# A change to a kernel

A Trainium2 kernel in raw Bass. Each change is traced through the code before it is run; then its result is given, and at the end why.

## The inputs

The reference program's inputs, by name, type and shape:

~~~text
x: float32 [4, 512, 256]
cond_1024: float32 [4, 256]
L0_cond_Wc: float32 [256, 1536]
L0_cond_bc: float32 [1536]
L0_cond_Wq: float32 [256, 256]
L0_cond_bq: float32 [256]
L0_cond_Wk: float32 [256, 256]
L0_cond_bk: float32 [256]
L0_cond_Wv: float32 [256, 256]
L0_cond_bv: float32 [256]
L0_cond_Wo: float32 [256, 256]
L0_cond_bo: float32 [256]
L0_cond_W1: float32 [256, 1024]
L0_cond_b1: float32 [1024]
L0_cond_W2: float32 [1024, 256]
L0_cond_b2: float32 [256]
L1_cond_Wm: float32 [256, 1536]
L1_cond_bm: float32 [1536]
L1_cond_Lam_re: float32 [64]
L1_cond_Lam_im: float32 [64]
L1_cond_B_re: float32 [64, 256]
L1_cond_B_im: float32 [64, 256]
L1_cond_C_re: float32 [256, 64]
L1_cond_C_im: float32 [256, 64]
L1_cond_D_diag: float32 [256]
L1_cond_log_step: float32 [64]
L1_cond_Wc: float32 [256, 512]
L1_cond_bc: float32 [512]
L1_cond_W1: float32 [256, 1024]
L1_cond_b1: float32 [1024]
L1_cond_W2: float32 [1024, 256]
L1_cond_b2: float32 [256]
L2_cond_norm1_g: float32 [256]
L2_cond_norm1_b: float32 [256]
L2_cond_Wq: float32 [256, 256]
L2_cond_Wk: float32 [256, 256]
L2_cond_Wv: float32 [256, 256]
L2_cond_Wo: float32 [256, 256]
L2_cond_norm2_g: float32 [256]
L2_cond_norm2_b: float32 [256]
L2_cond_W1: float32 [256, 1024]
L2_cond_W2: float32 [1024, 256]
L2_cond_ada_W: float32 [256, 1536]
L2_cond_ada_b: float32 [1536]
L3_cond_ln_g: float32 [256]
L3_cond_ln_b: float32 [256]
L3_cond_W1: float32 [256, 256]
L3_cond_b1: float32 [256]
L3_cond_W2: float32 [256, 8192]
L3_cond_b2: float32 [8192]
~~~

## The kernel

This version passes the check below. Parts that the changes do not touch are left out, as marked.

~~~python
from contextlib import ExitStack
import concourse.bass as bass
from concourse import mybir
F32 = mybir.dt.float32
BF16 = mybir.dt.bfloat16
I32 = mybir.dt.int32
ACT = mybir.ActivationFunctionType
ALU = mybir.AluOpType
AX = mybir.AxisListType
P = 128
B, T, D = 4, 512, 256
TT = T // P
DH = D // P
NH, HD = 16, 16
F = 1024
FM = F // P
# ... lines 17 to 29 left out
NG = 16
NSTEP = NG * 16
# ... lines 32 to 35 left out
def attention_schedule(rope):
    s = {}
    def put(n, *task):
        s.setdefault(n, []).append(task)
    for b in range(B):
# ... lines 41 to 46 left out
        for half in range(2):
            q, k = (-56 + 6 * half, -54 + 6 * half) if first else ((o - 12, o - 5), (o + 8, o + 14))[half]
            for at, c in ((q, "Q"), (k, "K")):
                put(at, c, b, half)
                if rope:
                    put(at + (0 if first else 4 if at == o - 12 else 3), "R" + c, b, half)
                put(at + (1 if first else 5), "S" + c, b, half)
                put(at + (1 if first else 20), "W" + c, b, half)
        for g in range(4):
            put((-52, -52, -46, -8)[g] if first else o + (18, 35, 50, 66)[g], "FILL", b, g)
        put(64 * b + 1, "V", b, 0)
# ... lines 58 to 63 stand in the diff
        put(16 * G + 18, "O", G, 0)
        put(16 * G + 19, "OSAVE", G, 0)
        put(16 * G + 23, "OLOAD", G, 0)
        if G % 2:
            put(16 * G + 27, "RCP", G // 2, 0)
            put(16 * G + 28, "RSAVE", G // 2, 0)
# ... lines 70 to 74 left out
def build(nc, A, out):
    misc = {}
    scheds = [attention_schedule(False), attention_schedule(True)]
    for a, sched in enumerate(scheds):
        for n in sorted(sched):
            for task in sched[n]:
                if task[0] in MISC_KINDS:
                    misc[(a,) + task] = sum(1 for k in misc if k[0] == a)
# ... lines 83 to 88 stand in the diff
            return nc.dram_tensor(name, shape, dt, kind="Internal").ap()
# ... lines 90 to 96 stand in the diff
        bias_bc = sb("bias_bc", [P, 4, D])
        ident = sb("ident", [P, P])
        rot = sb("rot", [P, P])
        rope = sb("rope", [P, 2, T])
        rows = sb("rows", [NROWS, P])
        col = sb("col", [P, NROWS])
# ... lines 103 to 107 left out
        mbias = sb("mbias", [96, 512])
        mcol = sb("mcol", [P, 2, 4, 96])
        mod = sb("mod", [P, 6, 2, 2, B])
        st6 = sb("st6", [P, TT, 6])
        mv = sb("mv", [P, TT, 2])
        ve = sb("ve", [P, TT])
# ... lines 114 to 124 stand in the diff
            ap = U[:, at[0]:at[0] + words]
            at[0] += words
            assert at[0] <= UW, at[0]
            return ap if dt == F32 else ap.bitcast(dt)
        QP = [take(1024, BF16).rearrange("p (j t) -> p j t", j=4) for _ in range(4)]
        KP = [take(1024, BF16).rearrange("p (j t) -> p j t", j=4) for _ in range(4)]
# ... lines 131 to 142 left out
        at[0] = 0
# ... lines 144 to 153 left out
        s5B = take(512).rearrange("p (a n) -> p a n", a=2)
        s5C = take(512).rearrange("p (a k n) -> p a k n", a=2, k=2)
        s5W = take(512).rearrange("p (a n) -> p a n", a=2)
        s5t = take(512).rearrange("p (a n) -> p a n", a=2)
        Wm0 = PH[:, :, :, :].rearrange("p a b t -> p (a b t)")[:, 0:3072].rearrange("p (k n) -> p k n", k=2)
        at[0] = 0
# ... lines 160 to 172 stand in the diff
        c4 = sb("c4", [B, D])
        c4s = sb("c4s", [B, 8])
        lnc = sb("lnc", [P, 2, 32])
        h3 = sb("h3", [P, 2, 32])
        b2row = [U[:, 8192 + 1024 * r:8192 + 1024 * (r + 1)] for r in range(2)]
        wrow = [U[:, 10240 + 1024 * r:10240 + 1024 * (r + 1)] for r in range(2)]
        modf = sb("modf", [P, 2, 2, B])
        czero, czero2 = sb("czero", [P, 1]), sb("czero2", [P, 1])
# ... lines 181 to 192 left out
        ld_mlp = [sem(f"ld_mlp{i}") for i in range(3)]
# ... lines 194 to 209 left out
        ln_stats, ln_rstd, ln_done = sem("ln_stats"), sem("ln_rstd"), sem("ln_done")
        class Chain:
            def __init__(self, eng, s):
                self.eng, self.s, self.n = eng, s, 0
# ... lines 214 to 217 left out
        def column(name, i):
            return col[:, ROWS[name][0] + i:ROWS[name][0] + i + 1]
        def batch(b):
            return x[:, TT * b:TT * (b + 1), :]
        def bank(i, n=512):
            return PS[:, i, 0:n]
        def tiles(part):
            return range(TT) if part is None else range(2 * part, 2 * part + 2)
        def norm_stats(v, link, k, b, waits, part=None):
# ... lines 227 to 237 left out
        def norm_rstd(pool, link, k):
            pool.wait_ge(ln_stats, k + 1)
            link(pool.tensor_tensor(rs[:, 0, :], ve[:, :], mhalf[:, :], ALU.pow))
            link(pool.tensor_tensor(rs[:, 1, :], rs[:, 0, :], rs[:, 0, :], ALU.mult))
            link(pool.tensor_tensor(rs[:, 1, :], rs[:, 1, :], ve[:, :], ALU.mult))
            link(pool.tensor_scalar(rs[:, 1, :], rs[:, 1, :], -0.5, 1.5, ALU.mult, ALU.add))
            pool.tensor_tensor(rs[:, 2, :], rs[:, 0, :], rs[:, 1, :], ALU.mult).then_inc(ln_rstd, 1)
        def norm_apply(v, k, b, waits, part=None):
# ... lines 246 to 251 left out
            if part != 0:
                ins.then_inc(ln_done, 1)
        def turn(pe, dst, half, src=None):
            for t in range(TT):
                s_ = xnorm[:, t, half * P:(half + 1) * P] if src is None else src(t)
# ... lines 257 to 291 left out
        def save_gates(sp, i):
            l = MOD_L[i]
            sp.wait_ge(mod_row, i + 1)
            sp.dma_start(d_gate[l, 0], mrow_f[32:32 + B, 0:D]).then_inc(gate_saved, 16)
            sp.dma_start(d_gate[l, 1], mrow_f[64:64 + B, D:2 * D]).then_inc(gate_saved, 16)
# ... lines 297 to 306 left out
        class Attention:
            def __init__(self, a, before):
                self.a, self.before, self.sched = a, before, scheds[a]
                n = f"a{a}_"
                self.st_full, self.st_read = sem(n + "st_full"), sem(n + "st_read")
                self.sm_full, self.sm_free = sem(n + "sm_full"), sem(n + "sm_free")
                self.pv_done, self.o_free = sem(n + "pv_done"), sem(n + "o_free")
                self.m_full, self.m_free = sem(n + "misc_full"), sem(n + "misc_free")
                self.split = [sem(n + f"split{i}") for i in range(2)]
                (self.saved, self.filled, self.mset, self.osaved, self.oloaded, self.sloaded, self.rsaved,
                 self.rloaded) = moved
                self.b0 = B * a
                self.rec, self.y = sem(n + "rec"), sem(n + "y")
                self.mlp = None
                self.xd = sem(n + "x_done")
                self.init = sem(n + "init")
                self.norm0 = 0 if a == 0 else 16
# ... lines 324 to 332 left out
            def lead(self):
                return self.tasks(-100, LEAD)
            def tail(self):
                return self.tasks(TAIL + 1, 1000)
            def pe_task(self, pe):
                def misc_done(ins):
                    ins.then_inc(self.m_full, 1)
                def task(kind, b, i):
# ... lines 341 to 379 left out
            def pe(self, pe):
                for s, n in self.before:
                    pe.wait_ge(s, n)
                for n in self.steps(self.pe_task(pe)):
# ... lines 384 to 404 left out
                    if n % 4 == 1 and 0 <= (n - 5) // 4 < NG * 4:
                        m = (n - 5) // 4
                        b, g, kt = m // 16, m // 4 % 4, m % 4
                        pe.wait_ge(self.st_read, 4 * m + 4)
# ... lines 409 to 416 left out
            def act_task(self, act):
                def task(kind, b, i):
                    if kind == "T":
# ... lines 420 to 425 left out
                        nc.scalar.activation(XN[:, b % 2, i, :], bank(7), ACT.Identity, bias=mod[:, m, 0, i, b:b + 1],
                                             scale=mod[:, m, 1, i, b:b + 1]).then_inc(self.m_free, 1)
                    elif kind in ("Q", "K"):
# ... lines 429 to 432 left out
                        if self.a == 0:
                            bias = bq16[:, i:i + 1] if kind == "Q" else column("L0_bk", i)
                            ins = nc.scalar.activation(o, bank(7), ACT.Identity, bias=bias,
                                                       scale=1.0 / HD if kind == "Q" else 1.0)
# ... lines 437 to 439 left out
                    elif kind == "V" and self.a == 1:
# ... lines 441 to 443 left out
                        nc.scalar.activation(Vt[:, 2 * i:2 * i + 2, :, 0:HD],
                                             bank(7).rearrange("p (t h c) -> p t h c", t=2, h=NH),
                                             ACT.Copy).then_inc(self.m_free, 1)
                    elif kind == "O":
# ... lines 448 to 450 left out
                        nc.scalar.activation(Osb[b % 2], bank(6), ACT.Copy).then_inc(self.o_free, 1)
                return task
            def act(self, act):
                for n in self.steps(self.act_task(act)):
                    if 0 <= n < NSTEP:
                        m, j = n // 4, n % 4
                        act.wait_ge(self.st_full, n + 1)
                        if j == 0 and m >= 2:
                            act.wait_ge(self.pv_done, m - 1)
                        nc.scalar.activation(PH[:, m % 2, j, :], bank(n % 2), ACT.Exp).then_inc(self.st_read, 1)
            def split_part(self, eng, link, kind, b, i, rest):
# ... lines 462 to 475 left out
                eng.tensor_tensor(d[:, 2, :], rest, d[:, 1, :], ALU.subtract).then_inc(self.split[i], 1)
            def dve_task(self, v, link):
                def task(kind, b, i):
# ... lines 479 to 500 left out
                    elif kind in ("RQ", "RK"):
# ... lines 502 to 505 left out
                        v.tensor_tensor(rt[k], bank(7), rope[:, 1, :], ALU.mult).then_inc(self.m_free, 1)
# ... lines 507 to 515 left out
                    elif kind == "NORM":
                        v.wait_ge(self.oloaded[b % 2], 32 * (self.b0 + b // 2 + 1))
                        v.wait_ge(self.rloaded[b % 2], 16 * (self.b0 + b // 2 + 1))
                        if b >= 2:
                            v.wait_ge(self.m_full, self.idx("PJ", b // 2 - 1, 1) + 1)
# ... lines 521 to 524 left out
                    elif kind == "PJ":
# ... lines 526 to 528 left out
                        if b:
                            v.wait_ge(self.xd, 2 * b + i - 1)
                        if b == B - 1:
                            v.wait_ge(self.mlp.xd, 1)
# ... lines 533 to 550 left out
                        v.tensor_reduce(mx[:, G % 2, c:c + 2], PS[:, 2 + (w - 1) % 4:4 + (w - 1) % 4, :],
                                        AX.X, ALU.max).then_inc(self.sm_free, 1)
            def pool_task(self, pool, link):
                def task(kind, b, i):
                    if kind == "LNS":
                        if i:
# ... lines 557 to 562 stand in the diff
                        if self.a == 0 and i == 0:
                            pool.wait_ge(ld_gate[0], 16)
                            pool.wait_ge(ln_done, self.norm0 + b + 1)
                            link(pool.tensor_tensor(gate_bias[:, :], gates[:, 0, 0, b, :], bias_bc[:, 1, :], ALU.mult))
                            for t in range(TT):
                                ins = pool.tensor_tensor(x[:, TT * b + t, :], x[:, TT * b + t, :], gate_bias[:, :], ALU.add)
                            link(ins)
                        pool.wait_ge(self.m_free, self.idx(kind, b, i) + 1)
                        xs = x[:, TT * b + 2 * i:TT * b + 2 * i + 2, :]
                        pool.tensor_tensor(xs, xs, tsc[:, 2 * i:2 * i + 2, :], ALU.add).then_inc(self.xd, 1)
                return task
            def pool(self, pool, link):
                for n in self.steps(self.pool_task(pool, link)):
                    pass
            def sync_task(self, sp):
                def task(kind, b, i):
# ... lines 579 to 582 left out
                    elif kind == "FILL":
                        g = i
                        sp.wait_ge(self.saved[g // 2], 32 * (self.b0 + b + 1))
                        if b:
                            sp.wait_ge(self.st_full, 64 * (b - 1) + 16 * (g + 1))
                        q = d_parts[self.a, 4 * b + 2 * (g // 2)]
                        k = d_parts[self.a, 4 * b + 2 * (g // 2) + 1]
                        for dst, src, plan in ((QP[g], q, ("000", "11", "2")), (KP[g], k, ("012", "01", "0"))):
                            slot = 0
                            for pieces in plan:
                                for c in pieces:
                                    s_ = src[64 * (g % 2):64 * (g % 2) + 64, int(c), :].rearrange(
                                        "(j d) t -> d j t", j=4)
                                    sp.dma_start(dst[16 * slot:16 * slot + 16, :, :], s_).then_inc(self.filled[g], 16)
# ... lines 597 to 620 left out
                    elif kind == "RLOAD":
                        sp.wait_ge(self.rsaved[b % 2], 16 * (self.b0 + b // 2 + 1))
                        sp.dma_start(Oden[b % 2], d_rec[self.a, b].unsqueeze(1).to_broadcast([8, HD, T])).then_inc(
                            self.rloaded[b % 2], 16)
                return task
        def share(lead, slot):
            return lead[len(lead) * slot // (2 * FM):len(lead) * (slot + 1) // (2 * FM)]
        class MLP:
            def __init__(self, l, before, xready, norm0, b1, func, bias_row, after, t_free):
                self.l, self.before, self.xready, self.norm0 = l, before, xready, norm0
                self.b1, self.func, self.bias_row, self.after, self.t_free = b1, func, bias_row, after, t_free
                n = f"m{l}_"
# ... lines 633 to 638 stand in the diff
                pe.wait_ge(ln_done, self.norm0 + b + 1)
                for s_, n in self.t_free(b):
                    pe.wait_ge(s_, n)
                if b:
                    pe.wait_ge(self.t_out, 2 * b)
                for half in range(2):
                    turn(pe, self.t_bank(b, half), half).then_inc(self.t_full, 1)
            def pe(self, pe, fill, lead):
                for s_, n in self.before:
                    pe.wait_ge(s_, n)
                if self.l != 1:
                    self.pe_transposes(pe, 0)
                pe.wait_ge(ld_mlp[self.l], 32)
                for b in range(B):
                    pe.wait_ge(self.t_out, 2 * b + 2)
                    for m in range(FM):
                        q = FM * b + m
                        if q >= 2:
                            pe.wait_ge(self.h_free, q - 1)
# ... lines 658 to 660 left out
                        ins.then_inc(self.h_full, 1)
# ... lines 662 to 668 left out
                    if b:
                        pe.wait_ge(self.acc_free, b)
                    else:
                        pe.wait_ge(self.t_out, 2)
                    for m in range(FM):
# ... lines 674 to 676 left out
                        pe.wait_ge(self.h_free, FM * b + m + 1)
# ... lines 678 to 680 left out
                    ins.then_inc(self.w2, 1)
                    if b + 1 < B:
                        fill(0, b)
            def act(self, act, fill, lead):
                for b in range(B):
                    for m in range(FM):
                        act.wait_ge(self.h_full, FM * b + m + 1)
                        if m == 0 and b:
                            act.wait_ge(self.w2, b)
                        bias = column(self.b1, m) if self.b1 else 0.0
                        nc.scalar.activation(H[:, m, :], bank(4 + (FM * b + m) % 2), self.func,
                                             bias=bias).then_inc(self.h_free, 1)
                        if b == B - 1:
                            for task in share(lead, m):
                                task()
                    fill(b)
                for m in range(FM):
                    for task in share(lead, FM + m):
                        task()
            def dve_norm(self, v, link, b):
                s_, n = self.xready
                norm_stats(v, link, self.norm0 + b, b, [(s_, n * (b + 1))])
                norm_apply(v, self.norm0 + b, b, [(self.t_full, 2 * b)] if b else
                           [(s5.t_full, 2 * B)] if self.l == 1 else [])
            def dve_modulate(self, v, b):
                if b >= 2:
                    v.wait_ge(self.h_full, FM * (b - 1))
                m = 2 * self.l + 1
                for half in range(2):
                    v.wait_ge(self.t_full, 2 * b + half + 1)
                    v.tensor_scalar(XN[:, b % 2, half, :], self.t_bank(b, half), mod[:, m, 1, half, b:b + 1],
                                    mod[:, m, 0, half, b:b + 1], ALU.mult, ALU.add).then_inc(self.t_out, 1)
            def dve(self, v, link, side, fill, lead):
                if self.l != 1:
                    self.dve_modulate(v, 0)
                for b in range(B):
# ... lines 717 to 720 left out
                    if b + 1 < B:
# ... lines 722 to 726 left out
                        if b == 0 and self.l != 1:
                            for t in self.after.tail():
                                if t[0] == "NORM":
                                    self.after.dve_task(v, link)(*t)
                        side(b)
# ... lines 732 to 738 stand in the diff
                        v.wait_ge(self.after.xd, B if self.l == 1 else 2 * (B - 1))
                    if b == 1 and self.l != 1:
                        v.wait_ge(self.after.xd, 2 * B)
                    v.tensor_tensor(tsc[:, :, :], PS[:, 0:TT, 0:D],
                                    gates[:, self.l % 2, 1, b:b + 1, :].to_broadcast([P, TT, D]),
                                    ALU.mult).then_inc(self.acc_free, 1)
# ... lines 745 to 748 left out
            def pool(self, pool, link, fill, lead):
                for b in range(B):
                    if b + 1 < B:
                        norm_rstd(pool, link, self.norm0 + b + 1)
                        fill(b)
                    else:
                        for task in lead:
                            task()
                    if self.bias_row is not None:
                        link(pool.tensor_tensor(gate_bias[:, :], gates[:, self.l % 2, 1, b, :],
                                                bias_bc[:, self.bias_row, :], ALU.mult))
                        pool.wait_ge(ln_done, self.norm0 + b + 1)
                        for t in range(TT):
                            ins = pool.tensor_tensor(x[:, TT * b + t, :], x[:, TT * b + t, :], gate_bias[:, :], ALU.add)
                        link(ins)
                    pool.wait_ge(self.acc_free, b + 1)
                    pool.tensor_tensor(batch(b), batch(b), tsc[:, :, :], ALU.add).then_inc(self.xd, 1)
                    if b == 0 and self.l != 1:
# ... lines 767 to 772 stand in the diff
                self.t_full, self.t_out = sem("s_t_full"), sem("s_t_out")
                self.bu_full, self.bu_free = sem("s_bu_full"), sem("s_bu_free")
                self.scan, self.yprod = sem("s_scan"), sem("s_yprod")
                self.c_full, self.acc_free, self.xd = sem("s_c_full"), sem("s_acc_free"), sem("s_x_done")
            def pe(self, pe):
                for s_, n in self.before:
                    pe.wait_ge(s_, n)
                def inputs(b):
                    pe.wait_ge(self.t_out, 2 * b + 2)
# ... lines 782 to 788 left out
                def outputs(b):
                    pe.wait_ge(self.yprod, b + 1)
                    if b:
                        pe.wait_ge(self.acc_free, b)
# ... lines 793 to 810 left out
            def pe_transposes(self, pe, b):
                pe.wait_ge(ln_done, self.norm0 + b + 1)
                if b:
                    pe.wait_ge(self.t_out, 2 * b)
                for half in range(2):
                    turn(pe, bank(6 + half), half).then_inc(self.t_full, 1)
            def dve_norm(self, v, link, b):
                    s_, n = self.xready
                    norm_stats(v, link, self.norm0 + b, b, [(s_, n * (b + 1))])
                    norm_apply(v, self.norm0 + b, b, [(self.t_full, 2 * b)] if b else [(mlp0.t_full, 2 * B)])
                    self.dve_modulate(v, b)
            def dve_modulate(self, v, b):
                    if b >= 3:
                        v.wait_ge(self.c_full, b - 2)
                    for half in range(2):
                        v.wait_ge(self.t_full, 2 * b + half + 1)
                        v.tensor_scalar(XS[b % 3][:, half, :], bank(6 + half), mod[:, 2, 1, half, b:b + 1],
                                        mod[:, 2, 0, half, b:b + 1], ALU.mult, ALU.add).then_inc(self.t_out, 1)
            def dve(self, v, link):
                def result(b):
                    v.wait_ge(self.c_full, b + 1)
                    if b == 0:
                        v.wait_ge(ld_gate[1], 16)
                        v.wait_ge(mlp0.xd, B)
                    else:
                        v.wait_ge(self.xd, b)
                    v.tensor_tensor(tsc[:, :, :], PS[:, 0:TT, 0:D],
                                    gates[:, 1, 0, b:b + 1, :].to_broadcast([P, TT, D]),
                                    ALU.mult).then_inc(self.acc_free, 1)
                for b in range(B):
# ... lines 841 to 848 left out
                    v.tensor_tensor(bu[1], bank(5), SS, ALU.mult).then_inc(self.bu_free, 1)
# ... lines 850 to 865 left out
            def pool(self, pool, link):
                def add(b):
                    pool.wait_ge(self.acc_free, b + 1)
                    pool.tensor_tensor(batch(b), batch(b), tsc[:, :, :], ALU.add).then_inc(self.xd, 1)
                for b in range(B):
                    if b + 2 < B:
                        norm_rstd(pool, link, self.norm0 + b + 2)
                    elif b + 2 == B:
                        norm_rstd(pool, link, mlp1.norm0)
                    pool.wait_ge(self.scan, b + 1)
                    if b >= 2:
                        pool.wait_ge(self.c_full, b - 1)
                    pool.tensor_tensor(ysc[b % 2][0], yst[b % 2], CC, ALU.mult)
                    pool.tensor_tensor(ysc[b % 2][1], yst[b % 2], SS, ALU.mult).then_inc(self.yprod, 1)
                    if b:
                        add(b - 1)
                add(B - 1)
# ... lines 883 to 1013 left out
        def mod_simple(v, link, i, m, s_shift, s_scale, g=None, b_=None):
# ... lines 1015 to 1029 left out
        def fill0_pe(pe, slot, b):
            i, W, C, nchunk = SETS[b]
            if slot < 2 and b == 0:
                tail_pe(pe, att0, mlp0, slot)
            if slot == 0:
                pe.wait_ge(mlp0.t_out, 2 * b + 4)
                mod_rows(pe, i, W, C, nchunk, [(ld_mid, 16 * 4)])
            elif slot == 2:
                if b == 0:
                    pe.wait_ge(att0.m_free, PJ0)
                mod_turn(pe, i, nchunk)
# ... lines 1041 to 1059 left out
        def s5_matrices_pe(pe):
            pe.wait_ge(s5_pre, 1)
            pe.wait_ge(mlp0.h_free, FM * B)
            for a in range(2):
                for k in range(DH):
                    pe.transpose(PS[:, 4, (2 * a + k) * P:(2 * a + k + 1) * P], s5W[:, a, k * P:(k + 1) * P], ident[:, :])
                    ins = pe.transpose(PS[:, 5, (2 * a + k) * P:(2 * a + k + 1) * P], s5C[:, a, k, :], ident[:, :])
            ins.then_inc(s5_tr, 1)
        def s5_matrices_dve(v):
            v.wait_ge(s5_tr, 1)
            v.tensor_copy(BT, bank(4).rearrange("p (a k n) -> p a k n", a=2, k=2))
            v.tensor_scalar(CT[:, 0, :], PS[:, 5, 0:D], c_(M2SG), None, ALU.mult)
            v.tensor_scalar(CT[:, 1, :], PS[:, 5, D:2 * D], -2.0, None, ALU.mult).then_inc(s5_ready, 1)
# ... lines 1073 to 1083 left out
        def fill1_pe(pe, slot, b):
            pe.wait_ge(mlp1.t_out, 2 * b + 4)
# ... lines 1086 to 1101 left out
        def fill1_act(act, b):
            if b == 1:
                for m in range(2):
                    act.wait_ge(l3_h, 1)
                    nc.scalar.activation(h3[:, m, 0:B], PS[:, 7, m * 32:m * 32 + B], ACT.Gelu,
                                         bias=column("L3_b1", m)).then_inc(l3_hg, 1)
        def cond_norm(v, link):
# ... lines 1109 to 1112 left out
            v.tensor_scalar(c4[:, :], c4[:, :], c4s[:, 6:7], c4s[:, 1:2], ALU.subtract, ALU.mult).then_inc(l3_ready, 1)
# ... lines 1114 to 1133 left out
        def nothing(*_):
# ... lines 1135 to 1138 left out
        class Low:
            def __init__(self, before, xready):
                self.before, self.xready = before, xready
            def pe(self, pe):
                for s_, n in self.before:
                    pe.wait_ge(s_, n)
# ... lines 1145 to 1152 left out
                for b in range(B):
# ... lines 1154 to 1156 left out
                    for half in range(2):
                        turn(pe, bank(6 + half), half,
                             lambda t: x[:, TT * b + t, half * P:(half + 1) * P]).then_inc(f_t, 1)
# ... lines 1160 to 1195 left out
            def act(self, act):
                for b in range(B):
                    for h in range(DH):
                        q = 2 * b + h
                        act.wait_ge(f_y, q + 1)
                        nc.scalar.activation(gT[b][:, h, :], bank(q % 4), ACT.Gelu).then_inc(f_yo, 1)
            def dve(self, v, link):
# ... lines 1203 to 1207 left out
                for b in range(B):
                    for half in range(2):
                        v.wait_ge(f_t, 2 * b + half + 1)
                        v.tensor_copy(xT[b][:, half, :], bank(6 + half)).then_inc(f_to, 1)
# ... lines 1212 to 1217 left out
                for b in range(B):
                    v.wait_ge(f_o, b + 1)
                    v.tensor_tensor(batch(b), batch(b), PS[:, 0:TT, 0:D], ALU.add).then_inc(f_oo, 1)
            def sync(self, sp):
                for b in range(B):
                    sp.wait_ge(f_oo, b + 1)
                    sp.dma_start(out[b].rearrange("(t p) d -> p t d", p=P), batch(b)).then_inc(out_done, 16)
# ... lines 1225 to 1238 stand in the diff
        att0.mlp, att1.mlp = mlp0, mlp2
        def calls(task, tasks):
            return [lambda t=t: task(*t) for t in tasks]
        block = ctx.enter_context(nc.Block())
        @block.tensor
        def _(pe):
            setup_pe(pe)
            for t in att0.lead():
                att0.pe_task(pe)(*t)
            att0.pe(pe)
            def s5_first():
                pe.wait_ge(mod_ready, 4)
# ... lines 1251 to 1257 stand in the diff
                pe.wait_ge(mlp1.t_out, 2 * B)
            mlp1.pe(pe, lambda slot, b: fill1_pe(pe, slot, b),
                    [att1_first] + calls(att1.pe_task(pe), att1.lead()))
            att1.pe(pe)
            mlp2.pe(pe, lambda slot, b: tail_pe(pe, att1, mlp2, slot) if slot < 2 and b == 0 else None, [])
            low.pe(pe)
        @block.scalar
        def _(act):
            act.dma_start(ident[:, :], A["const_ident"]).then_inc(ld_const, 16)
            act.dma_start(batch(0), A["x"][0].rearrange("(t p) d -> p t d", p=P)).then_inc(ld_x[0], 16)
# ... lines 1268 to 1270 left out
            for k, name in enumerate(("L0_cond_bv", "L0_cond_bo", "L0_cond_b2", "L1_cond_b2")):
                act.dma_start(bias_bc[:, k, :], A[name].partition_broadcast(P)).then_inc(ld_bias, 16)
# ... lines 1273 to 1285 left out
        def _(v):
            link = Chain(v, dve_c)
            setup_dve(v, link)
            lead = att0.lead()
# ... lines 1290 to 1294 left out
            mod_simple(v, link, 0, 1, SHIFT2, SCALE2)
            v.tensor_copy(czero2[:, :], czero[:, :]).then_inc(mods_set, 1)
            setup_columns(v, link)
            for t in lead[4:]:
                att0.dve_task(v, link)(*t)
            att0.dve(v, link)
# ... lines 1301 to 1308 stand in the diff
                att1.set_ones(v, link)
            mlp1.dve(v, link, lambda b: cond_norm(v, link) if b == 0 else None,
                     lambda b: fill1_dve(v, link, b), calls(att1.dve_task(v, link), att1.lead()[:4]) +
                     [att1_ones] + calls(att1.dve_task(v, link), att1.lead()[4:]))
            att1.dve(v, link)
            mlp2.dve(v, link, nothing, nothing, [])
            low.dve(v, link)
        @block.gpsimd
        def _(pool):
            link = Chain(pool, pool_c)
            att0.set_ones(pool, link)
            pool.wait_ge(att0.init, 1)
# ... lines 1321 to 1332 left out
        def _(sp):
# ... lines 1334 to 1343 left out
            for b in range(1, B):
                sp.dma_start(batch(b), A["x"][b].rearrange("(t p) d -> p t d", p=P)).then_inc(ld_x[b], 16)
            save_gates(sp, 0)
            load_gates(sp, 0)
            lead = [t for t in att0.tasks(-100, 1000)]
            for t in lead[:len(att0.lead())]:
                att0.sync_task(sp)(*t)
            sp.dma_start(W1[:, :, :], view(A["L0_cond_W1"])).then_inc(ld_mlp[0], 16)
            sp.dma_start(W2[:, :, :], view(A["L0_cond_W2"])).then_inc(ld_mlp[0], 16)
# ... lines 1353 to 1364 left out
            sp.wait_ge(att0.pv_done, 4 * NG)
# ... lines 1366 to 1369 left out
            sp.wait_ge(att0.m_free, PJ0)
# ... lines 1371 to 1377 left out
                                         ld_bc, 16)
            for k, name in enumerate(("L2_cond_Wq", "L2_cond_Wk", "L2_cond_Wv", "L2_cond_Wo")):
                sp.dma_start(WA[:, k], view(A[name])).then_inc(ld_wa, 16)
            save_gates(sp, 1)
            load_mbias(sp, A["L1_cond_bc"], 1)
            load_gates(sp, 1)
# ... lines 1384 to 1390 stand in the diff
            load_gates(sp, 2)
            w3, b3 = view(A["L3_cond_W2"]), A["L3_cond_b2"]
            def load_ring(r):
                for j in range(4):
                    c = slice(2048 * j + 1024 * r, 2048 * j + 1024 * (r + 1))
                    sp.dma_start(ring[j], w3[:, :, c]).then_inc(ld_ring[r], 16)
                    sp.dma_start(b2row[r][32 * j:32 * j + 32, :], b3[c].partition_broadcast(32)).then_inc(ld_b2[r], 16)
            sp.wait_ge(mlp1.t_full, 2)
            sp.wait_ge(s5.c_full, B)
# ... lines 1400 to 1408 left out
            for j in range(4):
                sp.dma_start(raw_a1[:, j], d_low[j].rearrange("b (h d r) -> d b h r", h=DH, r=RANK)).then_inc(ld_low, 16)
            lead = [t for t in att1.tasks(-100, 1000)]
            for t in lead[:len(att1.lead())]:
                att1.sync_task(sp)(*t)
            sp.wait_ge(mlp1.w2, B)
            sp.dma_start(W1[:, :, :], view(A["L2_cond_W1"])).then_inc(ld_mlp[2], 16)
            sp.dma_start(W2[:, :, :], view(A["L2_cond_W2"])).then_inc(ld_mlp[2], 16)
# ... lines 1417 to 1432 left out
def kernel(**inputs):
# ... lines 1434 to 1438 left out
    arrays, args = {}, {}
    for name, value in list(inputs.items()) + list(constants().items()):
        a = _np.ascontiguousarray(value)
        arrays[f"in_{name}_dram"] = a
        args[name] = nc.dram_tensor(f"in_{name}_dram", a.shape, _mybir.dt.from_np(a.dtype), kind="ExternalInput").ap()
# ... lines 1444 to 1447 left out
~~~

## The check

Each version is built for the chip and then run in the instruction-level simulator with its race detector on. The run must end, and the outputs must be finite and agree with the reference within bounds. A version can fail by a data race, a semaphore race, a deadlock, NaN or inf, wrong values, a read of memory that it has not written, or a refusal by the build. The simulator fills memory that was never written with NaN and refuses most reads of bytes that still belong to an earlier tile.

## Change 1, to the kernel above

~~~diff
--- before.py
+++ after.py
@@ -58,6 +58,7 @@
         put(64 * b + 4, "V", b, 1)
         put(64 * b + 91, "PJ", b, 0)
         put(64 * b + 94, "PJ", b, 1)
+        put(226 + 6 * b, "W1S", b, 0)
     for G in range(NG):
         put(16 * G - 10, "M", G, 0)
         put(16 * G - 9, "MROW", G, 0)
@@ -83,6 +84,9 @@
     with ExitStack() as ctx:
         def sb(name, shape, dt=F32):
             return ctx.enter_context(nc.sbuf_tensor(name, shape, dt))
+        def alias(name, shape):
+            with nc.sbuf_tensor(name, shape, mybir.dt.float32r) as t:
+                return t
         def sem(name):
             return ctx.enter_context(nc.semaphore(name))
         def scratch(name, shape, dt=F32):
@@ -90,7 +94,9 @@
         PS = ctx.enter_context(nc.psum_tensor("PS", [P, 8, 512], F32))
         x = sb("x", [P, B * TT, D])
         WA = sb("WA", [P, 4, DH, D])
+        W1R = alias("W1R", [P, DH, F])
         W1 = sb("W1", [P, DH, F])
+        W2R = alias("W2R", [P, FM, D])
         W2 = sb("W2", [P, FM, D])
         gates = sb("gates", [P, 2, 2, B, D])
         gate_bias = sb("gate_bias", [P, D])
@@ -114,11 +120,14 @@
         rs = sb("rs", [P, 3, TT])
         mhalf = sb("mhalf", [P, TT])
         xnorm = sb("xnorm", [P, TT, D])
+        XNR = alias("XNR", [P, 2, DH, T])
         XN = sb("XN", [P, 2, DH, T])
         tsc = sb("tsc", [P, 4, D])
+        PHR = alias("PHR", [P, 2, 4, T])
         PH = sb("PH", [P, 2, 4, T])
         H = PH[:, :, :, :].rearrange("p a b t -> p (a b) t")
         UW = 21504
+        UR = alias("UR", [P, UW])
         U = sb("U", [P, UW])
         at = [0]
         def take(words, dt=F32):
@@ -160,13 +169,19 @@
         bu = [take(T) for _ in range(2)]
         ysc = [[take(T) for _ in range(2)] for _ in range(2)]
         yst = [take(T) for _ in range(2)]
-        XS = [take(2 * T).rearrange("p (h t) -> p h t", h=2) for _ in range(3)]
+        XS2 = take(2 * T)
+        at[0] = 6144
+        XS = [t.rearrange("p (h t) -> p h t", h=2) for t in (take(2 * T), take(2 * T), XS2)]
         at[0] = 0
         xT = [take(2 * T).rearrange("p (h t) -> p h t", h=2) for _ in range(B)]
         gT = [take(2 * T).rearrange("p (h t) -> p h t", h=2) for _ in range(B)]
         z1 = [take(T) for _ in range(B)]
         z2 = [take(T) for _ in range(B)]
         btr = take(2 * B * D).rearrange("p (a b d) -> p a b d", a=2, b=B)
+        W1h = UR[:, 0:2048].rearrange("p (k n) -> p k n", k=DH)
+        W2h = UR[:, 2048:4096].rearrange("p (m n) -> p m n", m=FM)
+        XH = UR[:, 4096:6144].rearrange("p (a k t) -> p a k t", a=2, k=DH)
+        HH = PHR[:, 1]
         sv = sb("sv", [P, 64])
         lam = sb("lam", [P, 4])
         lam_i = sb("lam_i", [P, 1], I32)
@@ -557,6 +572,16 @@
                             norm_rstd(pool, link, self.norm0 + b)
                     elif kind == "MLS":
                         norm_rstd(pool, link, self.mlp.norm0)
+                    elif kind == "W1S":
+                        if b == 0:
+                            pool.wait_ge(ld_mlp[self.mlp.l], 32)
+                            pool.wait_ge(self.st_full, NSTEP - 32)
+                        c = slice(512 * (b % 2), 512 * (b % 2 + 1))
+                        pool.tensor_tensor(W1h[:, b // 2, c], W1[:, b // 2, c], czero[:, 0:1].to_broadcast([P, 512]),
+                                           ALU.add).then_inc(self.mlp.w_high, 1)
+                        pool.wait_ge(self.mlp.w_high, b + 1)
+                        pool.tensor_tensor(W1R[:, b // 2, c], W1[:, b // 2, c], W1h[:, b // 2, c].bitcast(F32),
+                                           ALU.subtract).then_inc(self.mlp.w_low, 1)
                     elif kind in ("SQ", "SK") and (b, i) != (0, 0):
                         self.split_part(pool, link, kind, b, i, Onum[1] if b == 0 else resid)
                     elif kind == "PJ":
@@ -633,6 +658,7 @@
                 self.t_full, self.t_out = sem(n + "t_full"), sem(n + "t_out")
                 self.h_full, self.h_free = sem(n + "h_full"), sem(n + "h_free")
                 self.w2, self.acc_free, self.xd = sem(n + "w2"), sem(n + "acc_free"), sem(n + "x_done")
+                self.batch_w2 = 1
             def t_bank(self, b, half):
                 return bank((6 if b or self.l == 1 else 2) + half)
             def pe_transposes(self, pe, b):
@@ -732,7 +758,7 @@
                     else:
                         for task in lead:
                             task()
-                    v.wait_ge(self.w2, b + 1)
+                    v.wait_ge(self.w2, self.batch_w2 * (b + 1))
                     if b:
                         v.wait_ge(self.xd, b)
                     if b == 0:
@@ -767,6 +793,126 @@
                         for t in self.after.tail():
                             if t[0] == "PJ":
                                 self.after.pool_task(pool, link)(*t)
+        class SplitMLP(MLP):
+            def __init__(self, *args):
+                super().__init__(*args)
+                n = f"m{self.l}_"
+                self.w_high, self.w_low = sem(n + "w_high"), sem(n + "w_low")
+                self.x_low, self.h_low = sem(n + "x_low"), sem(n + "h_low")
+                self.batch_w2 = FM
+            def pe(self, pe, fill, lead):
+                for s_, n in self.before:
+                    pe.wait_ge(s_, n)
+                self.pe_transposes(pe, 0)
+                pe.wait_ge(self.w_low, 4)
+                def product1(q):
+                    b, m = q // FM, q % FM
+                    if m == 0:
+                        pe.wait_ge(self.x_low, b + 1)
+                    if q >= 2:
+                        pe.wait_ge(self.h_free, q - 1)
+                    c = slice(m * P, (m + 1) * P)
+                    for k in range(DH):
+                        for i, (w, a) in enumerate(((W1h, XH), (W1h, XNR), (W1R, XH))):
+                            ins = pe.matmul(bank(4 + q % 2), w[:, k, c], a[:, b % 2, k, :],
+                                            start=(k == 0 and i == 0), stop=(k == 1 and i == 2))
+                    ins.then_inc(self.h_full, 1)
+                def product2(q):
+                    b, m = q // FM, q % FM
+                    if m == 0 and b:
+                        pe.wait_ge(self.acc_free, b)
+                    if b == 0:
+                        pe.wait_ge(self.t_out, 2)
+                        pe.wait_ge(self.w_low, 5 + m // 2)
+                    pe.wait_ge(self.h_low, q + 1)
+                    for t in range(TT):
+                        c = slice(t * P, (t + 1) * P)
+                        for i, (a, w) in enumerate(((HH, W2h), (HH, W2R), (PHR[:, 0], W2h))):
+                            ins = pe.matmul(bank(t, D), a[:, q % 4, c], w[:, m, :],
+                                            start=(m == 0 and i == 0), stop=(m == FM - 1 and i == 2))
+                    ins.then_inc(self.w2, 1)
+                product1(0)
+                product1(1)
+                for q in range(FM * B):
+                    b, m = q // FM, q % FM
+                    if b and m in (1, 2):
+                        fill(m, b - 1)
+                    if m == 3 and b + 1 < B:
+                        self.pe_transposes(pe, b + 1)
+                    if q + 2 < FM * B:
+                        product1(q + 2)
+                    product2(q)
+                    if b == B - 1:
+                        for task in share(lead, 2 * m) + share(lead, 2 * m + 1):
+                            task()
+                    elif m == FM - 1:
+                        fill(0, b)
+            def act(self, act, fill, lead):
+                for c in range(4):
+                    if c == 0:
+                        act.wait_ge(ld_mlp[self.l], 32)
+                        act.wait_ge(self.after.st_full, NSTEP)
+                    nc.scalar.activation(W2h[:, 2 * c:2 * c + 2, :], W2[:, 2 * c:2 * c + 2, :],
+                                         ACT.Copy).then_inc(self.w_high, 1)
+                for q in range(FM * B):
+                    act.wait_ge(self.h_full, q + 1)
+                    if q >= 4:
+                        act.wait_ge(self.w2, q - 3)
+                    bias = column(self.b1, q % FM) if self.b1 else 0.0
+                    nc.scalar.activation(PH[:, 0, q % 4, :], bank(4 + q % 2), self.func, bias=bias)
+                    nc.scalar.activation(HH[:, q % 4, :], bank(4 + q % 2), self.func, bias=bias).then_inc(self.h_free, 1)
+            def dve_modulate(self, v, b):
+                if b >= 2:
+                    v.wait_ge(self.h_full, FM * (b - 1))
+                m = 2 * self.l + 1
+                for half in range(2):
+                    v.wait_ge(self.t_full, 2 * b + half + 1)
+                    scale, shift = mod[:, m, 1, half, b:b + 1], mod[:, m, 0, half, b:b + 1]
+                    v.tensor_scalar(XN[:, b % 2, half, :], self.t_bank(b, half), scale, shift, ALU.mult, ALU.add)
+                    v.tensor_scalar(XH[:, b % 2, half, :], self.t_bank(b, half), scale, shift, ALU.mult,
+                                    ALU.add).then_inc(self.t_out, 1)
+                v.wait_ge(self.t_out, 2 * b + 2)
+                v.tensor_tensor(XNR[:, b % 2], XN[:, b % 2], XH[:, b % 2].bitcast(F32), ALU.subtract).then_inc(self.x_low, 1)
+            def pool(self, pool, link, fill, lead):
+                def w2_low(c):
+                    pool.wait_ge(self.w_high, 5 + c)
+                    pool.tensor_tensor(W2R[:, 2 * c:2 * c + 2, :], W2[:, 2 * c:2 * c + 2, :],
+                                       W2h[:, 2 * c:2 * c + 2, :].bitcast(F32), ALU.subtract).then_inc(self.w_low, 1)
+                def tail(i):
+                    for t in self.after.tail():
+                        if t[0] == "PJ" and t[2] == i:
+                            self.after.pool_task(pool, link)(*t)
+                def add(b):
+                    pool.wait_ge(self.acc_free, b + 1)
+                    pool.tensor_tensor(batch(b), batch(b), tsc[:, :, :], ALU.add).then_inc(self.xd, 1)
+                w2_low(0)
+                for q in range(FM * B):
+                    b, m = q // FM, q % FM
+                    pool.wait_ge(self.h_free, q + 1)
+                    pool.tensor_tensor(PHR[:, 0, q % 4, :], PH[:, 0, q % 4, :], HH[:, q % 4, :].bitcast(F32),
+                                       ALU.subtract).then_inc(self.h_low, 1)
+                    if q < 3:
+                        w2_low(q + 1)
+                    if m == 0:
+                        if b + 1 < B:
+                            norm_rstd(pool, link, self.norm0 + b + 1)
+                            fill(b)
+                        else:
+                            lead[0]() if lead else None
+                    elif m == 1 and b:
+                        add(b - 1)
+                    elif m in (3, 5) and b == 1:
+                        tail(m // 4)
+                    elif m == 4 and b == B - 1:
+                        lead[1]() if lead else None
+                    if m == 6 and self.bias_row is not None:
+                        link(pool.tensor_tensor(gate_bias[:, :], gates[:, self.l % 2, 1, b, :],
+                                                bias_bc[:, self.bias_row, :], ALU.mult))
+                        pool.wait_ge(ln_done, self.norm0 + b + 1)
+                        for t in range(TT):
+                            ins = pool.tensor_tensor(x[:, TT * b + t, :], x[:, TT * b + t, :], gate_bias[:, :], ALU.add)
+                        link(ins)
+                add(B - 1)
         class S5:
             def __init__(self, before, xready, norm0):
                 self.before, self.xready, self.norm0 = before, xready, norm0
@@ -1225,14 +1371,14 @@
                 sp.wait_ge(out_done, 16 * B)
         PJ0, PJ1 = (len([k for k in misc if k[0] == a]) for a in range(2))
         att0 = Attention(0, [])
-        mlp0 = MLP(0, [(att0.st_read, NSTEP)], (att0.xd, 2), 4, "L0_b1", ACT.Gelu, 2, att0, lambda b: [
+        mlp0 = SplitMLP(0, [(att0.st_read, NSTEP)], (att0.xd, 2), 4, "L0_b1", ACT.Gelu, 2, att0, lambda b: [
             [(att0.sm_free, 8 * NG)], [(att0.o_free, NG), (att0.m_free, att0.idx("PJ", B - 1, 0))],
             [(att0.m_free, PJ0), (mod_ready, 2)], [(mod_ready, 3)]][b])
         s5 = S5([(s5_ready, 1), (mlp0.acc_free, B)], (mlp0.xd, 1), 8)
         mlp1 = MLP(1, [(s5.acc_free, B), (s5.bu_free, B)], (s5.xd, 1), 12, "L1_b1", ACT.Gelu_apprx_tanh, 3, s5,
                    lambda b: [[(s5.t_out, 2 * B)], [], [(l3_ready, 2), (l3_hg, 2)], [(l3_wr, 1)]][b])
         att1 = Attention(1, [(mlp1.acc_free, B), (mlp1.h_free, FM * B)])
-        mlp2 = MLP(2, [(att1.st_read, NSTEP)], (att1.xd, 2), 20, None, ACT.Gelu, None, att1, lambda b: [
+        mlp2 = SplitMLP(2, [(att1.st_read, NSTEP)], (att1.xd, 2), 20, None, ACT.Gelu, None, att1, lambda b: [
             [(att1.sm_free, 8 * NG)], [(att1.o_free, NG), (att1.m_free, att1.idx("PJ", B - 1, 0))],
             [(att1.m_free, PJ1)], []][b])
         low = Low([(mlp2.t_out, 2 * B), (mlp2.acc_free, B), (mlp2.h_free, FM * B)], (mlp2.xd, 1))
@@ -1251,7 +1397,8 @@
                 s5.pe_transposes(pe, 0)
             def s5_second():
                 s5.pe_transposes(pe, 1)
-            mlp0.pe(pe, lambda slot, b: fill0_pe(pe, slot, b), [nothing, nothing, s5_first, lambda: s5_matrices_pe(pe), s5_second, nothing])
+            mlp0.pe(pe, lambda slot, b: fill0_pe(pe, slot, b), [nothing, nothing, nothing, s5_first, nothing,
+                                                                  s5_second, lambda: s5_matrices_pe(pe), nothing])
             s5.pe(pe)
             def att1_first():
                 pe.wait_ge(l3_wr, 2)
@@ -1301,8 +1448,8 @@
             def s5_side(b):
                 (s5_decay, s5_angles, s5_tables)[b](v, link)
             mlp0.dve(v, link, s5_side, lambda b: fill0_dve(v, link, b),
-                     [lambda: s5.dve_norm(v, link, 0), lambda: s5_matrices_dve(v),
-                      lambda: s5.dve_norm(v, link, 1)])
+                     [lambda: s5.dve_norm(v, link, 0), lambda: s5.dve_norm(v, link, 1),
+                      lambda: s5_matrices_dve(v)])
             s5.dve(v, link)
             def att1_ones():
                 v.wait_ge(low_saved, 128)
@@ -1384,7 +1531,7 @@
             sp.wait_ge(mod_row, 3)
             load_mbias(sp, A["L2_cond_ada_b"], 3)
             save_gates(sp, 3)
-            sp.wait_ge(mlp0.w2, B)
+            sp.wait_ge(mlp0.w2, FM * B)
             sp.dma_start(W1[:, :, :], view(A["L1_cond_W1"])).then_inc(ld_mlp[1], 16)
             sp.dma_start(W2[:, :, :], view(A["L1_cond_W2"])).then_inc(ld_mlp[1], 16)
             sp.wait_ge(mlp0.xd, B)
~~~

### Trace

1. Hunks in order.
 - Schedule: task `W1S` at n = 226, 232, 238, 244.
 - `alias` plus W1R, W2R, XNR, PHR, UR: float32r names placed before W1, W2, XN, PH, U.
 - XS moves inside U. W1h, W2h, XH are views of UR; HH is PHR half 1.
 - Pool `W1S`: writes W1h and W1R, increments `w_high` and `w_low`.
 - `batch_w2` scales the DVE wait on `w2`.
 - `SplitMLP`: new PE, ACT, DVE and Pool streams; banks 0-3, 4/5, 2/3, 6/7; semaphores `w_high`, `w_low`, `x_low`, `h_low`.
 - mlp0 and mlp2 become SplitMLP; the PE and DVE leads are reordered; the sync wait on `mlp0.w2` becomes FM*B.

2. Do the aliases cover the same bytes? Each is entered, released, and followed at once by an allocation of equal shape with 4-byte elements. W1R and W1 are both 2*1024 words; UR and U are both 21504. A stack-like allocator returns the same address, with no lasting growth. The same bytes are used under both names in turn, each read under the name that last wrote them: W1 by DMA, W1R by Pool, W1R by PE. This closes.

3. Is U space free for the splits? QP[0..3] fill words 0-4095 and KP[0..3] fill 4096-8191. FILL of group g waits for `64 * (b - 1) + 16 * (g + 1)` scores, so `st_full` 224 = 192 + 32 frees QP[0] and QP[1] of batch 3. W1h is 0-2047: safe after `NSTEP - 32`. W2h is 2048-4095, QP[2] and QP[3], written by ACT after `st_full` 256. XH is 4096-6143, written by DVE after transposes that PE issues behind all scores. These close.

4. S5 views. bu takes 0-1023, ysc 1024-3071, yst 3072-4095, XS2 4096-5119; XS[0] is 6144-7167 and XS[1] 7168-8191. The early norms touch XS[0] and XS[1] only, clear of the 6144 split words. The offsets of the s5 table views rest on left-out lines; they do not decide this point.

5. W1S on Pool, first trip b=0: waits `ld_mlp` 32 and `st_full` 224, writes W1h[:,0,0:512] with `.then_inc(self.mlp.w_high, 1)`, then `pool.wait_ge(self.mlp.w_high, b + 1)`, so 1. Middle trip b=2: wait 3. Last trip b=3: wait 4. With Pool alone these are exact. The Trainium skill says consecutive Pool instructions are no barrier between Q7 cores, so this wait is the stated completion order for W1h.

6. Who else increments `w_high`? In `SplitMLP.act`, four copies into W2h each carry `.then_inc(self.w_high, 1)`. Is the first ordered after Pool's wait for 4? ACT waits only `ld_mlp` 32 and `after.st_full` NSTEP. `st_full` comes from PE scores. The printed Pool chain for W1S ends in `w_low`, which PE waits on only in `SplitMLP.pe`, after all scores. ACT does not wait on `w_low`. ACT's O task releases `o_free` and has no printed wait on Pool.

7. Concrete bad order: Pool has `w_high` = 3 and its b=3 high write is in flight. PE finishes score 256 and ACT copies chunk 0: `w_high` = 4. Pool's wait for 4 passes on ACT's increment, and W1h's last chunk is read before its own completion is signalled. Timing makes this rare: 32 score steps separate 224 from 256. Still, no edge excludes it, so one wait can be met by two different increments. The later waits `5 + c` follow Pool's four increments on its own queue.

8. MLP data flow. q=0: ACT writes PH[0,0] and HH[0], `h_free` 1; Pool subtracts, `h_low` 1; PE multiplies, `w2` 1. q=4: ACT waits `w2` 1, so slot 0 is free. q=31: `w2` 28, satisfied by product2(27). The two activations are in FIFO order on ACT. Banks 4/5 alternate behind `h_free` q-1; banks 2/3 hold transposes of batch 0 until `t_out` 2 precedes product2(0). The order is carried.

9. Lead order. Eight PE entries give lead[m] at batch 3. `s5_matrices_pe` runs at q=30 and needs `h_free` 32; product1(31) was issued at q=29 and ACT needs `w2` 28. No cycle there. DVE's order norm 0, norm 1, matrices matches PE's 3, 5, 6.

10. Pool against DVE around batch 1. Pool at q=8 runs `norm_rstd(norm0 + 2)`, waiting on stats of batch 2; `add(0)` follows only at q=9. DVE's task PJ(3,i) has `v.wait_ge(self.mlp.xd, 1)`, given by `add(0)`. In the kernel above Pool ran the PJ tail at `b == 0`, before `norm_rstd` of batch 2, so DVE must multiply PJ before it applies norm 2. If the inherited `dve` uses unsplit `dve_norm`, PJ also precedes stats 2. Then DVE waits for Pool's q=9 while Pool waits at q=8: a cycle. The DVE lines that place PJ are left out, so this stays a strong possibility, not a proven one.

11. Other operands. Pool touches only SBUF in the new code. Matmul pairs are float32r on both sides, written by Pool, ACT and DVE under float32r names. Subtractions read the high part bitcast to F32. The sync wait 32 matches 32 `w2` increments, and the DVE wait 8*(b+1) matches too.

12. Weighing. The printed lines establish that `w_high` is raised by Pool and ACT with nothing ordering ACT's increments after Pool's waits 1 to 4. That point lies at the end of attention, ahead of the possible Pool/DVE cycle in batch 1 of the MLP. The forecast is a semaphore race on `w_high`, with deadlock as the next candidate.

Verdict before the run: it fails with a semaphore race (chance of passing: 13 in 100).

### Result

The version failed with a semaphore race.

~~~text
SemaphoreRace: Activation (I-6018) increments semaphore 207:m0_w_high from 4 to 5 and is not ordered after Pool (I-9334)'s wait for it >= 1, which can be met by Pool (I-9332) (incremented it to 1) and also by this update: on hardware the wait may pass after either.
~~~

## Trying a fix

Steps 6 and 7 found this fault. Activation I-6018 is the first `W2h` copy, raising `m0_w_high` from 4 to 5; Pool I-9332 is the b=0 high write, I-9334 its wait for 1. ACT must first wait for the four `w_low` increments that follow Pool's waits.

~~~diff
--- before.py
+++ after.py
@@ -853,4 +853,5 @@
                         act.wait_ge(ld_mlp[self.l], 32)
                         act.wait_ge(self.after.st_full, NSTEP)
+                        act.wait_ge(self.w_low, 4)
                     nc.scalar.activation(W2h[:, 2 * c:2 * c + 2, :], W2[:, 2 * c:2 * c + 2, :],
                                          ACT.Copy).then_inc(self.w_high, 1)
~~~

Pool raises `w_low` to 4 only after its own waits 1 to 4 on `w_high`, so every ACT increment now follows them, in both split MLPs. `w_low` 5 needs ACT's first copy, so no cycle arises there. The larger risk is the deadlock of step 10, which this race may have hidden: Pool waits for the batch 2 statistics at q=8 before `add(0)`. Chance of passing: 30 in 100.

The patched version deadlocked.

~~~text
DeadlockException: Deadlock detected!
simulate(): machine quiescent with 15 timeline(s) still parked — deadlock:
  Core 0: PL waits for DVE, DVE waits for PL.
  Core 0: PL is stuck at I-9391 (TensorTensor, kernel.py:255): ln_stats (Sem151) is 6 and must be >= 7. DVE I-7799 (TensorScalarPtr, kernel.py:252) would add 1, but comes 11 instructions after I-7783, where DVE is stuck; 17 more instructions woul
~~~

### A second try, on top of the first

The `w_high` race is gone; the deadlock of step 10, which it hid, now shows. The rest of the message is cut. Pool is stuck at I-9391 in `norm_rstd(norm0 + 2)`: `norm0` is 4, so k = 6 and `ln_stats` must reach 7. Pool runs it at q=8, where `m == 0`, before `add(0)` at q=9. DVE is stuck at I-7783, 11 instructions before I-7799, which would raise `ln_stats`. Likely that is the PJ task of batch 3, which waits for `self.mlp.xd` 1, given only by `add(0)`. The old Pool stream added batch b-1 before batch b+1's `norm_rstd`. A repair must restore that order. Running the block at `m == 2` does so for every batch, the last one's `lead[0]` included, and still precedes PE's transposes at `m == 3`.

~~~diff
--- before.py
+++ after.py
@@ -895,5 +895,5 @@
                     if q < 3:
                         w2_low(q + 1)
-                    if m == 0:
+                    if m == 2:
                         if b + 1 < B:
                             norm_rstd(pool, link, self.norm0 + b + 1)
~~~

At q=9 `add(0)` needs `acc_free` 1, which rests on product2(7) and `h_low` 8, both reachable. Pool has then given `h_low` 11 before it waits for statistics at q=10, so PE can finish product2(10) and reach the transposes at q=11. ACT's q=10 needs only `h_full` 11 and `w2` 7. The left-out Pool `fill` and the DVE order around `side` remain risks, as do races after this point, which no run has yet reached. Chance of passing: 70 in 100.

The patched version passed the check.

The run confirms that the two patches together pass; the patched version was not run on a chip. Both orders are real cures, not a quieter check. ACT's `W2h` copies give up their overlap with Pool's `W1S` subtractions; a separate semaphore for ACT would keep it. The second try's "A repair must restore that order" is too strict: a change on DVE's side of the cycle could also break it. Which wait held DVE rests on left-out lines and on the cut part of the message, and stays a likely reading.

## Why change 1 failed

Two rules decide the case. The first comes from the message: an increment that can meet a wait has to be ordered after it, or after the increments that the wait counted. Before the change `w_high` did not exist, and `MLP.pe` waited on `ld_mlp` before its products, whose own lines are left out.

The second is that two in-order streams stop when each waits for something that the other issues later. Before the change Pool ran `add` of one batch, and the `PJ` tail, ahead of the next `norm_rstd`.

Harm of the race on a chip is unclear. An early pass lets the subtraction start before the `W1h` write has signalled. Both instructions cover the same partitions, so each Q7 core reads what it wrote itself. The Trainium skill's GPSIMD page describes stale reads across different cores. Not run.

The trace in hindsight. The forecast was right on both counts: a semaphore race on `w_high`, with deadlock as the next candidate. Steps 6 and 7 decided the first. Step 7 worked the wait for 4, while the message names the wait for 1; both belong to the same unordered set of four.

Step 5's reason in "so this wait is the stated completion order for W1h" does not fit: the cited hazard concerns partitions a different core wrote, and here writer and reader cover the same partitions. The wait does stand for completion of the write in the code, but not while ACT also raises `w_high` with nothing ordering its increments after the wait or after the increments that the wait counts.

Step 7's "rare" is a guess. Step 2 assumed how the allocator reuses a released address. Step 10's cycle rested on the left-out placement of `PJ` on DVE. With the race gone, the second run showed a Pool/DVE deadlock at the Pool wait that step 10 had named, and the patched version, with `norm_rstd` behind `add(b - 1)`, passed. That DVE waited in `PJ` remains likely.

To carry over. When increments of one semaphore come from more than one engine or queue, check for every wait on it that each increment not meant to meet that wait is ordered after the wait, or after the increments that the wait counts, even if the totals add up. When it also reorders an engine's stream, check that no wait was moved ahead of the work that releases the engine it waits for.
